# A change to a kernel

A Trainium2 kernel in raw Bass. Each change is traced through the code before it is run; then its result is given, and at the end why.

## The inputs

From the reference program:

~~~python
kernel_name = 'mk_adj_preln_d2_adj_r2_e12f38'
~~~

The reference program's inputs, by name, type and shape:

~~~text
x: float32 [10000, 128]
adj: float32 [10000, 10000]
L0_gnn_item_feat: float32 [10000, 128]
L0_gnn_W_item: float32 [128, 128]
L0_gnn_b_item: float32 [128]
L0_gnn_W_user: float32 [128, 128]
L0_gnn_b_user: float32 [128]
L1_gnn_gcn_w: float32 [128, 128]
L1_gnn_gcn_b: float32 [128]
L1_gnn_ln_g: float32 [128]
L1_gnn_ln_b: float32 [128]
L1_gnn_w_in: float32 [128, 512]
L1_gnn_conv_w: float32 [256, 4]
L1_gnn_conv_b: float32 [256]
L1_gnn_w_xp: float32 [256, 40]
L1_gnn_w_dt: float32 [8, 256]
L1_gnn_b_dt: float32 [256]
L1_gnn_A_log: float32 [256, 16]
L1_gnn_D_skip: float32 [256]
L1_gnn_w_out: float32 [256, 128]
~~~

## The kernel

This version passes the check below. Parts that the changes do not touch are left out, as marked.

~~~python
from contextlib import ExitStack
import concourse.bass as bass
from concourse import mybir
ALU = mybir.AluOpType
ACT = mybir.ActivationFunctionType
F32 = mybir.dt.float32
BF16 = mybir.dt.bfloat16
F32R = mybir.dt.float32r
CONSTS = 7
P = 128
D = 128
NODES = 10000
CW = 512
NC = -(-NODES // CW)
LASTW = NODES - (NC - 1) * CW
FULL = NODES // P
REST = NODES - FULL * P
GT = 3
NG = FULL // GT
RING = 5
FEAT_LOADS = 4
SPLIT = 6
STEPS = 16
NS = 16
DI = 256
HALF = DI // P
RANK = 8
TAPS = 4
EPS = 1e-5
FRONT_ACT = ["h", "square", "lnvar", "rstd", "norm", "norm_hi", "xc0", "xc1", "tap0", "tap1", "z0", "z1",
             "xabs", "xexp", "xln", "xsig", "dt_signed", "bc_hi", "bc_mid",
             "raw0", "abs0", "raw1", "abs1", "dexp", "dln", "zabs", "zexp", "zln", "zsig"]
FRONT_DVE = ["centre", "scaled", "norm_lo", "conv0", "conv1", "conv2", "conv3", "conv4", "conv5", "xmin",
             "dt_pair", "bc_rest", "bc_low", "one_e", "dt", "zmin"]
FRONT_POOL = ["u", "lost", "log", "dtu", "gate"]
FRONT_PE = ["gcn", "mean", "var", "xc0", "xc1", "z0", "z1", "dbc", "dt0", "dt1"]
class Count:
    def __init__(self, i, a, b):
        self.i, self.a, self.b = i, a, b
    def __add__(self, n):
        return Count(self.i, self.a, self.b + n)
    def __sub__(self, n):
        return Count(self.i, self.a, self.b - n)
    def __mul__(self, n):
        return Count(self.i, self.a * n, self.b * n)
def val(c):
    if isinstance(c, Count):
        assert c.b > 0, "a wait that isn't above zero in the first turn"
        return c.i * c.a + c.b if c.b else c.i * c.a
    return c
def act_at(c, name):
    return c * len(FRONT_ACT) + FRONT_ACT.index(name) + 1
def dve_at(c, name):
    return c * len(FRONT_DVE) + FRONT_DVE.index(name) + 1
def pool_at(c, name):
    return c * len(FRONT_POOL) + FRONT_POOL.index(name) + 1
def pe_at(c, name):
    return c * len(FRONT_PE) + FRONT_PE.index(name) + 1
def known(c, least):
    return c is not None and (not isinstance(c, int) or c >= least)
def row_tiles(w):
    return [(r, min(P, w - r * P)) for r in range(-(-w // P))]
def row_parts(w):
    whole, rest = divmod(w, P)
    return [(P, 0, whole)] + ([(rest, whole, whole + 1)] if rest else [])
def gnn_mamba(nc, adj_main, adj_last, adj_rest, x, featT, w_itemT, b_item, w_userT, b_user,
              gcn_w, gcn_b, ln_g, ln_b, w_in, conv_w, conv_b, w_xp, w_dt4, dt_rule, b_dt, A_log, D_skip, w_out, out):
    with ExitStack() as ctx:
        sbuf_start = nc.sbuf_base
        def sem(name):
            return ctx.enter_context(nc.semaphore(name))
        x1_dram = nc.dram_tensor("x1_dram", (NODES, D), F32, kind="Internal").ap()
        ctx.enter_context(nc.sbuf_tensor("all_sbuf", [P, (nc.sbuf_usable_end - nc.sbuf_base) // 4 - 32], F32))
        top = {"both": -(-sbuf_start // 32) * 32}
        def place(where, name, shape, dt=F32):
            size = 2 if dt == BF16 else 4
            for n in shape[1:]:
                size *= n
            t = nc.alloc_sbuf_tensor_at(name, shape, dt, offset=top[where])
            top[where] += -(-size // 32) * 32
            assert top[where] <= nc.sbuf_usable_end, (name, top[where] - nc.sbuf_usable_end)
            return t
        def both(name, shape, dt=F32):
            return place("both", name, shape, dt)
        adjb = both("adjb", [P, RING + 1, GT, CW])
        adjr = both("adjr", [REST, 2, CW])
        node_h = both("node_h", [P, (FULL + 1) * D])
        ident = both("ident", [P, P])
        mean_w = both("mean_w", [P, P])
        gcn_w_s = both("gcn_w_s", [P, D])
        w_in_hi = both("w_in_hi", [P, 2 * DI], F32R)
        w_in_lo = both("w_in_lo", [P, 2 * DI], F32R)
# ... lines 93 to 119 left out
        def rows4(name):
            return place("layer0", name, [P, CW])
# ... lines 122 to 125 left out
        aggT = agg_w[:, :]
        item_raw = [agg_w, x1_w]
        w_in_raw = user_w
        small_raw = userT
        w_itemT_s = place("layer0", "w_itemT_s", [P, D])
        w_userT_s = place("layer0", "w_userT_s", [P, D])
        bias_b = place("layer0", "bias_b", [P, 2, D])
        def pair(name):
            return place("layer1", name, [P, HALF, CW])
        pick = place("layer1", "pick", [P, 2 * NS, P], BF16)
        u = [pair(f"u{k}") for k in range(2)]
        dt = [pair(f"dt{k}") for k in range(2)]
        dtu = [pair(f"dtu{k}") for k in range(2)]
        gate = [pair(f"gate{k}") for k in range(2)]
        ta, tb, gh = pair("ta"), pair("tb"), pair("gh")
        g_s, h_s = gh[:, 0, :], gh[:, 1, :]
        norm_hi = place("layer1", "norm_hi", [P, CW], F32R)
        norm_lo = place("layer1", "norm_lo", [P, CW], F32R)
        parts = [place("layer1", f"parts{k}", [P, CW], BF16) for k in range(2)]
        rest_s = place("layer1", "rest_s", [P, CW])
        dt_pair = place("layer1", "dt_pair", [4 * RANK, CW], F32R)
        x1_in = place("layer1", "x1_in", [P, CW])[:, :].rearrange("p (r d) -> p r d", d=D)
        xc = place("layer1", "xc", [P, HALF, CW + TAPS - 1])
        decay = [pair(f"decay{k}") for k in range(2)]
        drive = [pair(f"drive{k}") for k in range(4)]
        hist = [pair(f"hist{k}") for k in range(2)]
        ysum = [pair(f"ysum{k}") for k in range(2)]
        def bank(name):
            return ctx.enter_context(nc.psum_tensor(name, [P, CW], F32))
        acc = [bank(f"acc{i}") for i in range(2)]
# ... lines 156 to 165 left out
        item_kept = sem("item_kept")
        item_split = sem("item_split")
        slot_in = [sem(f"adj_in{i}") for i in range(RING + 1)]
        rest_in = sem("rest_in")
        group_used = sem("group_used")
        tile_used = sem("tile_used")
        adj_hi_ready = sem("adj_hi_ready")
        adj_split = sem("adj_split")
        item_hi_ready = sem("item_hi_ready")
        item_rest_ready = sem("item_rest_ready")
        w_in_raw_in = sem("w_in_raw_in")
        weights_hi = sem("weights_hi")
        weights_lo = sem("weights_lo")
        pick_cleared = sem("pick_cleared")
        pick_ready = sem("pick_ready")
        acc_full = sem("acc_full")
        acc_read = sem("acc_read")
        x_loaded = sem("x_loaded")
        user_bn = sem("user_bn")
# ... lines 185 to 199 left out
        node_ready = sem("node_ready")
# ... lines 201 to 204 left out
        front_dve = sem("front_dve")
# ... lines 206 to 224 left out
        def width(c):
            return LASTW if isinstance(c, int) and c == NC - 1 else CW
        def slot_of(g):
            return (g % RING, g // RING) if g < NG - 1 else (RING, 0)
        TURNS = [(NG - 1) // RING] * RING + [1]
        def rounds(fori, one_round):
            def at(f):
                one_round(*[k if 0 <= k < NC else None for k in (f + 1, f, f - 1, f - 2)], f % 2)
            for f in range(-1, 4):
                at(f)
            with fori(0, (NC - 6) // 2) as i:
                for k in range(2):
                    one_round(Count(i, 2, 5 + k), Count(i, 2, 4 + k), Count(i, 2, 3 + k), Count(i, 2, 2 + k), k)
            for f in range(NC - 2, NC + 2):
                at(f)
        def chunks0(fori, one_chunk):
            for c in range(3):
                one_chunk(c, c % 2)
            with fori(0, (NC - 4) // 2) as i:
                one_chunk(Count(i, 2, 3), 1)
                one_chunk(Count(i, 2, 4), 0)
            one_chunk(NC - 1, (NC - 1) % 2)
        item_banks = b_all + c_all
        def items_at(g, all_so_far):
            return [k for k in range(NC) if (4 * k // GT <= g if all_so_far else 4 * k // GT == g)]
        def scan_index(s, f, n):
            return (s, n) if n < NS else (f, n - NS)
        def settled(engine):
            engine.wait_ge(consts, CONSTS)
        @block.sync
        def _(sp):
            def load_feat(k):
                cut = NC // FEAT_LOADS * 4 * P
                e = min((k + 1) * cut, NODES)
                sp.dma_start(node_h[:, k * cut:e], featT[:, k * cut:e]).then_inc(feat_in[k], 16)
            sp.dma_start(w_itemT_s[:, :], w_itemT).then_inc(weights_in, 16)
            load_feat(0)
            sp.dma_start(small_raw[0:1, DI:DI + D], b_item.rearrange("(a n) -> a n", a=1)).then_inc(weights_in, 16)
            sp.dma_start(small_raw[0:1, DI + D:DI + 2 * D], b_user.rearrange("(a n) -> a n", a=1)).then_inc(weights_in, 16)
            sp.dma_start(w_userT_s[:, :], w_userT).then_inc(weights_in, 16)
            sp.dma_start(small_raw[0:4 * RANK, 0:DI], w_dt4).then_inc(weights_in, 16)
            sp.dma_start(dt_rule_c[:, :], dt_rule).then_inc(weights_in, 16)
            sp.dma_start(w_in_raw[:, :], w_in).then_inc(w_in_raw_in, 16)
# ... lines 268 to 305 left out
            def chunk0(c, par):
                for g in range(NG):
                    if not known(c, 1) and g in (1, 6, 13):
                        load_feat((0, 1, 6, 13).index(g))
                    load_adj(0, c, g, par)
                    if g == 18 and known(c, 1):
                        store_x1(c - 1)
                    if g == 0:
                        load_x(c, par)
# ... lines 315 to 343 left out
            def store_out(t, par):
                sp.wait_ge(out_ready, val(t + 1))
                w = width(t)
                if w == CW:
                    sp.dma_start(out[bass.ds(val(t * CW), CW), :].rearrange("(r p) d -> p r d", p=P), x1_in
                                 ).then_inc(out_stored, 16)
                else:
                    whole = w // P * P
                    sp.dma_start(out[t * CW:t * CW + whole, :].rearrange("(r p) d -> p r d", p=P),
                                 x1_in[:, 0:w // P, :]).then_inc(out_stored, 16)
                    sp.dma_start(out[t * CW + whole:NODES, :], x1_in[0:w - whole, w // P, :]
                                 ).then_inc(out_stored, 16)
            def one_round(a, f, s, t, par):
                for g in range(NG):
                    if a is not None:
                        load_adj(1, a, g, 1 - par)
                    if t is not None and g == 2:
                        load_x1(t, par)
                    if t is not None and g == 18:
                        store_out(t, par)
                    if f is None and s is None and t is None and g == 16:
                        store_x1(NC - 1)
                        sp.wait_ge(x1_stored, (NC + 1) * 16)
# ... lines 367 to 369 left out
        def _(pool):
# ... lines 371 to 379 left out
            for k in range(NC):
                n_ = min(4, FULL - 4 * k)
                at_ = slice(4 * k * D, (4 * k + n_) * D)
                pool.wait_ge(item_hi_ready, k + 1)
                nc.gpsimd.tensor_tensor(item_lo[:, at_], item_raw[k % 2][:, 0:n_ * D], item_hi[:, at_].bitcast(F32),
                                        ALU.subtract).then_inc(item_split, 1)
            ld = [(gcn_w_s[:, :], gcn_w),
                  (w_out_s[:, :, :], w_out.rearrange("(h p) d -> p h d", p=P)),
# ... lines 388 to 398 left out
            for dst, src in ld:
                pool.dma_start(dst, src).then_inc(weights1_in, 16)
            def add_up(s, n, par):
                if s is None or n == 0:
                    return
                pool.wait_ge(weighed, val(s * NS + (n + 1)))
                if n > 1:
                    pool.wait_ge(summed, val(s * (NS - 1) + (n - 1)))
                w = width(s)
                y = ysum[par][:, :, 0:w]
                nc.gpsimd.tensor_tensor(y, y, drive[n % 4][:, :, 0:w], ALU.add).then_inc(summed, 1)
            def one_round(a, f, s, t, par):
                if f is None and s is None and t is None:
                    pool.wait_ge(acc_full, NC)
                    nc.gpsimd.memset(pick[:, :, :], 0.0).then_inc(pick_cleared, 1)
                    for k in range(3):
                        pool.wait_ge(pick_cleared, k + 1)
                        nc.gpsimd.affine_select(out=pick[:, :, :], in_=pick[:, :, :], compare_op=ALU.not_equal,
                                                fill=1.0, base=-32 * (k + 1), pattern=[[-1, 2 * NS], [0, P]],
                                                channel_multiplier=1).then_inc(pick_cleared if k < 2 else pick_ready, 1)
                for n in range(STEPS):
                    if n == 0:
                        add_up(t, NS - 1, par)
                    elif f is None or n not in (8, 12, 14):
                        add_up(s, n - 1, 1 - par)
                    if t is not None and n == 3:
                        pool.wait_ge(skip_added, val(t * 2 + 2))
                        pool.wait_ge(front_pool, val(pool_at(t, "gate")))
                        w = width(t)
                        y = ysum[par][:, :, 0:w]
                        nc.gpsimd.tensor_tensor(y, y, gate[par][:, :, 0:w], ALU.mult).then_inc(gated, 1)
                    if f is None:
                        continue
                    w = width(f)
                    if n == 8:
                        pool.wait_ge(front_act, val(act_at(f, "xsig")))
                        nc.gpsimd.tensor_tensor(u[par][:, :, 0:w], u[par][:, :, 0:w], ta[:, :, 0:w],
                                                ALU.mult).then_inc(front_pool, 1)
                        add_up(s, n - 1, 1 - par)
                    if n == 12:
                        pool.wait_ge(front_dve, val(dve_at(f, "one_e")))
                        pool.wait_ge(front_act, val(act_at(f, "dln")))
                        nc.gpsimd.tensor_tensor(gh[:, :, 0:w], ta[:, :, 0:w], gh[:, :, 0:w],
                                                ALU.subtract).then_inc(front_pool, 1)
                        pool.wait_ge(front_pool, val(pool_at(f, "lost")))
                        nc.gpsimd.tensor_tensor(tb[:, :, 0:w], tb[:, :, 0:w], gh[:, :, 0:w],
                                                ALU.add).then_inc(front_pool, 1)
                        add_up(s, n - 1, 1 - par)
                    if n == 14:
                        pool.wait_ge(front_dve, val(dve_at(f, "dt")))
                        if known(f, 2):
                            pool.wait_ge(drive_ready, val((f - 1) * NS))
                        nc.gpsimd.tensor_tensor(dtu[par][:, :, 0:w], dt[par][:, :, 0:w], u[par][:, :, 0:w],
                                                ALU.mult).then_inc(front_pool, 1)
                        add_up(s, n - 1, 1 - par)
                    if n == 15:
                        pool.wait_ge(front_act, val(act_at(f, "zsig")))
                        nc.gpsimd.tensor_tensor(gate[par][:, :, 0:w], gate[par][:, :, 0:w], ta[:, :, 0:w],
                                                ALU.mult).then_inc(front_pool, 1)
            rounds(pool.Fori, one_round)
        @block.scalar
        def _(act):
# ... lines 461 to 468 left out
            def item_part1(k):
                n_ = min(4, FULL - 4 * k)
                act.wait_ge(item_kept, k + 1)
                nc.scalar.activation(item_hi[:, 4 * k * D:(4 * k + n_) * D], item_raw[k % 2][:, 0:n_ * D],
                                     ACT.Copy).then_inc(item_hi_ready, 1)
            def take_lnv(k, w, stat, count):
                act.wait_ge(stat, val(count))
                for rows, a, b in row_parts(w):
                    ins = nc.scalar.activation(lnv[0:rows, k, a:b], moments[0:rows, k, a:b, 1], ACT.Ln,
                                               bias=eps_c[0:rows, :])
                return ins
            def take_rstd(k, w, lnv_done, count):
                act.wait_ge(lnv_done, val(count))
                for rows, a, b in row_parts(w):
                    ins = nc.scalar.activation(rstd4[0:rows, k, a:b], lnv[0:rows, k, a:b], ACT.Exp, scale=-0.5)
                return ins
            def normed(k, w, src, shift_done, count, write):
                act.wait_ge(shift_done, val(count))
                for r, rows in row_tiles(w):
                    ins = nc.scalar.activation(write(r, rows), src[0:rows, r, :], ACT.Relu,
                                               bias=nmr4[0:rows, k, r:r + 1], scale=rstd4[0:rows, k, r:r + 1])
                return ins
            def keep_acc(c, cc, par, dst):
                w = width(c)
                act.wait_ge(acc_full, val(cc + 1))
                return nc.scalar.activation(dst[:, 0:w], acc[par][:, 0:w], ACT.Copy)
            def node_rows(c):
                node = node_h[:, :].rearrange("p (t d) -> p t d", d=D)
                if isinstance(c, int):
                    write = lambda r, rows: node[0:rows, c * 4 + r, :]
                else:
                    write = lambda r, rows: node_h[0:rows, bass.ds(val(c * CW + r * D), D)]
                normed(1, width(c), x1_s, x1_shift, c + 1, write).then_inc(node_ready, 1)
            def split_hi(c, g, w):
                slot, turn = slot_of(g)
                act.wait_ge(slot_in[slot], val((c * TURNS[slot] + turn + 1) * 16))
                for j in range(GT):
                    t = g * GT + j
                    if t >= SPLIT or known(c, 1):
                        act.wait_ge(tile_used, val(c * FULL + t - SPLIT + 1))
                    nc.scalar.activation(adj_hi[:, t % SPLIT, 0:w], adjb[:, slot, j, 0:w], ACT.Copy
                                         ).then_inc(adj_hi_ready, 1)
            def chunk0(c, par):
                w = width(c)
                for g in range(NG):
# ... lines 514 to 534 left out
                    if g == 17:
                        if known(c, 1):
                            act.wait_ge(rows_done, val(c))
                        act.wait_ge(userT_done, val(c + 1))
                        nc.scalar.activation(userT[:, 0:w], misc[1][:, 0:w], ACT.Copy).then_inc(userT_kept, 1)
                    if known(c, 1) and g == 19:
                        node_rows(c - 1)
# ... lines 542 to 546 left out
            def decays(c, m, par):
                if c is None:
                    return
                if m == 0:
                    act.wait_ge(front_dve, val(dve_at(c, "dt")))
                if m >= 2 or known(c, 1):
                    act.wait_ge(scanned, val(c * NS + (m - 1)))
                w = width(c)
                for h in range(HALF):
                    ins = nc.scalar.activation(decay[m % 2][:, h, 0:w], dt[par][:, h, 0:w], ACT.Exp,
                                               scale=Aneg_c[:, h, m:m + 1])
                ins.then_inc(decay_ready, 1)
            def keep_state(c, m):
                if c is None:
                    return
                act.wait_ge(scanned, val(c * NS + (m + 1)))
                w = width(c)
                nc.scalar.activation(state[:, m, :], hist[m % 2][:, :, w - 1], ACT.Copy).then_inc(state_kept, 1)
            def one_round(a, f, s, t, par):
                if f is None and s is None and t is None:
                    act.wait_ge(rows_done, NC - 1)
                    keep_acc(NC - 1, NC - 1, (NC - 1) % 2, aggT).then_inc(acc_read, 1)
                    take_lnv(1, LASTW, x1_stat, NC).then_inc(x1_lnv, 1)
                    take_rstd(1, LASTW, x1_lnv, NC).then_inc(x1_rstd, 1)
                    node_rows(NC - 1)
                    return
                for n in range(STEPS):
                    c, m = scan_index(s, f, n + 1)
                    if n + 1 < NS:
                        decays(c, m, 1 - par)
                    c, m = (t, NS - 1) if n == 0 else (s, n - 1)
                    keep_state(c, m)
                    if f is None:
                        continue
                    w = width(f)
                    if n == 0:
                        if known(f, 1):
# ... lines 584 to 589 left out
                    if n == 2:
                        act.wait_ge(front_dve, val(dve_at(f, "centre")))
                        nc.scalar.activation(g_s[:, 0:w], h_s[:, 0:w], ACT.Square).then_inc(front_act, 1)
                    if n == 3:
# ... lines 594 to 598 left out
                    if n == 4:
                        act.wait_ge(front_dve, val(dve_at(f, "scaled")))
                        nc.scalar.activation(h_s[:, 0:w], h_s[:, 0:w], ACT.Identity, bias=ln_b_c[:, :],
                                             scale=ln_g_c[:, :]).then_inc(front_act, 1)
                        act.wait_ge(front_act, val(act_at(f, "norm")))
                        nc.scalar.activation(norm_hi[:, 0:w], h_s[:, 0:w], ACT.Copy).then_inc(front_act, 1)
                    if n == 5:
                        for h in range(HALF):
# ... lines 607 to 674 left out
        def _(dve):
# ... lines 676 to 696 left out
            def stat_ops(k, w, src):
                for r, rows in row_tiles(w):
                    ins = nc.vector.bn_stats(stats[0:rows, k, r, :], src[0:rows, r, :])
                return ins
            def aggr_ops(k, w):
                for r, rows in row_tiles(w):
                    ins = nc.vector.bn_aggr(moments[0:rows, k, r, :], stats[0:rows, k, r, :])
                return ins
            def shift_ops(k, w):
                for rows, a, b in row_parts(w):
                    ins = nc.vector.scalar_tensor_tensor(out=nmr4[0:rows, k, a:b], in0=moments[0:rows, k, a:b, 0],
                                                         scalar=-1.0, in1=rstd4[0:rows, k, a:b],
                                                         op0=ALU.mult, op1=ALU.mult)
                return ins
            def rows_bias(c):
                dve.wait_ge(rows_done, val(c + 1))
                if known(c, 1):
                    dve.wait_ge(x1_stored, val(c * 16))
                    dve.wait_ge(node_ready, val(c))
                m = misc[0][:, :].rearrange("p (r d) -> p r d", d=D)
                for rows, a, b in row_parts(width(c)):
                    ins = nc.vector.tensor_tensor(x1_s[0:rows, a:b, :], m[0:rows, a:b, :],
                                                  bias_b[0:rows, 1:2, :].broadcast_to([rows, b - a, D]), ALU.add)
                ins.then_inc(rows_biased, 1)
            def rows_x1(c, par):
                dve.wait_ge(rows_biased, val(c + 1))
                for rows, a, b in row_parts(width(c)):
                    ins = nc.vector.scalar_tensor_tensor(out=x1_s[0:rows, a:b, :], in0=x1_s[0:rows, a:b, :],
                                                         scalar=0.0, in1=x_in[par][0:rows, a:b, :],
                                                         op0=ALU.max, op1=ALU.add)
                ins.then_inc(x1_ready, 1)
            def rows_stats(c):
                dve.wait_ge(x1_ready, val(c + 1))
                stat_ops(1, width(c), x1_s).then_inc(x1_bn, 1)
            def rows_moments(c):
                settled(dve)
                dve.wait_ge(x1_bn, val(c + 1))
                aggr_ops(1, width(c)).then_inc(x1_stat, 1)
            def rows_shift(c):
                dve.wait_ge(x1_rstd, val(c + 1))
                shift_ops(1, width(c)).then_inc(x1_shift, 1)
            def split_lo(c, g, w):
                slot, _ = slot_of(g)
                for j in range(GT):
                    t = g * GT + j
                    dve.wait_ge(adj_hi_ready, val(c * FULL + t + 1))
                    nc.vector.tensor_tensor(adj_lo[:, t % SPLIT, 0:w], adjb[:, slot, j, 0:w],
                                            adj_hi[:, t % SPLIT, 0:w].bitcast(F32), ALU.subtract
                                            ).then_inc(adj_split, 1)
# ... lines 746 to 776 left out
            def drives(c, m, par):
                if c is None:
                    return
                dve.wait_ge(b_spread, val(c * NS + (m + 1)))
                if m == 0:
                    dve.wait_ge(front_pool, val(pool_at(c, "dtu")))
                if m >= 4 or known(c, 1):
                    dve.wait_ge(scanned, val(c * NS + (m - 3)))
                if m >= 5:
                    dve.wait_ge(summed, val(c * (NS - 1) + (m - 4)))
                elif m < 4 and known(c, 1):
                    dve.wait_ge(summed, val((c - 1) * (NS - 1) + (m + 12)))
                w = width(c)
                nc.vector.tensor_tensor(drive[m % 4][:, :, 0:w], dtu[par][:, :, 0:w],
                                        b_all[m % 2][:, None, 0:w].broadcast_to([P, HALF, w]),
                                        ALU.mult).then_inc(drive_ready, 1)
            def scans(c, m):
                if c is None:
                    return
                w = width(c)
                dve.wait_ge(decay_ready, val(c * NS + (m + 1)))
                dve.wait_ge(drive_ready, val(c * NS + (m + 1)))
                if m >= 2 or known(c, 1):
                    dve.wait_ge(weighed, val(c * NS + (m - 1)))
                    dve.wait_ge(state_kept, val(c * NS + (m - 1)))
                for h in range(HALF):
                    ins = nc.vector.tensor_tensor_scan(hist[m % 2][:, h, 0:w], decay[m % 2][:, h, 0:w],
                                                       drive[m % 4][:, h, 0:w], state[:, m, h:h + 1],
                                                       ALU.mult, ALU.add)
                ins.then_inc(scanned, 1)
# ... lines 807 to 813 left out
                if m == 0:
                    dst = ysum[par]
                    if known(c, 2):
                        dve.wait_ge(projected, val(c - 1))
                nc.vector.tensor_tensor(dst[:, :, 0:w], hist[m % 2][:, :, 0:w],
                                        c_all[m % 2][:, None, 0:w].broadcast_to([P, HALF, w]),
                                        ALU.mult).then_inc(weighed, 1)
            def one_round(a, f, s, t, par):
                if f is None and s is None and t is None:
                    rows_bias(NC - 1)
                    rows_x1(NC - 1, (NC - 1) % 2)
                    rows_stats(NC - 1)
                    rows_moments(NC - 1)
                    rows_shift(NC - 1)
                    dve.wait_ge(node_ready, NC)
                    nc.vector.memset(xc[:, :, 0:TAPS - 1], 0.0).then_inc(conv_tail, 1)
                    dve.wait_ge(x1_stored, (NC + 1) * 16)
                    return
                for n in range(STEPS):
                    if n + 1 < NS:
                        drives(s, n + 1, 1 - par)
                    scans(s, n)
                    if n == 0:
                        weighs(t, NS - 1, par)
                    else:
                        weighs(s, n - 1, 1 - par)
                    if t is not None and n == 2:
                        w = width(t)
                        dve.wait_ge(summed, val((t + 1) * (NS - 1)))
# ... lines 843 to 858 left out
                    if n == 2:
                        dve.wait_ge(front_pe, val(pe_at(f, "mean")))
                        nc.vector.tensor_tensor(h_s[:, 0:w], h_s[:, 0:w], misc[1][:, 0:w],
                                                ALU.subtract).then_inc(front_dve, 1)
                    if n == 3:
                        dve.wait_ge(front_act, val(act_at(f, "rstd")))
                        nc.vector.tensor_tensor(h_s[:, 0:w], h_s[:, 0:w], g_s[:, 0:w],
                                                ALU.mult).then_inc(front_dve, 1)
                    if n == 4:
                        dve.wait_ge(front_act, val(act_at(f, "norm_hi")))
                        nc.vector.tensor_tensor(norm_lo[:, 0:w], h_s[:, 0:w], norm_hi[:, 0:w].bitcast(F32),
                                                ALU.subtract).then_inc(front_dve, 1)
                    if n == 6:
                        dve.wait_ge(front_act, val(act_at(f, "tap1")))
                        for k in range(TAPS - 1):
                            for h in range(HALF):
                                j = k * HALF + h
                                if j >= HALF:
                                    dve.wait_ge(front_dve, val(dve_at(f, f"conv{j - HALF}")))
                                nc.vector.scalar_tensor_tensor(
                                    out=u[par][:, h, 0:w], in0=xc[:, h, k:k + w], scalar=conv_w_c[:, h, k:k + 1],
                                    in1=u[par][:, h, 0:w], op0=ALU.mult, op1=ALU.add).then_inc(front_dve, 1)
                        dve.wait_ge(front_dve, val(dve_at(f, "conv5")))
                        nc.vector.tensor_copy(xc[:, :, 0:TAPS - 1], xc[:, :, w:w + TAPS - 1]).then_inc(conv_tail, 1)
                    if n in (8, 15):
                        x_, src = ("x", u) if n == 8 else ("z", gate)
                        dve.wait_ge(front_act, val(act_at(f, x_ + "ln")))
                        nc.vector.scalar_tensor_tensor(out=ta[:, :, 0:w], in0=src[par][:, :, 0:w], scalar=0.0,
                                                       in1=ta[:, :, 0:w], op0=ALU.min,
                                                       op1=ALU.subtract).then_inc(front_dve, 1)
                    if n == 10:
                        dve.wait_ge(front_act, val(act_at(f, "bc_hi")))
                        nc.vector.scalar_tensor_tensor(out=dt_pair[:, 0:w], in0=misc[0][0:4 * RANK, 0:w],
                                                       scalar=dt_rule_c[:, 0:1], in1=rest_s[0:4 * RANK, 0:w],
                                                       op0=ALU.mult, op1=ALU.add).then_inc(front_dve, 1)
                        nc.vector.tensor_tensor(rest_s[64:128, 0:w], misc[0][64:128, 0:w], parts[par][64:128, 0:w],
                                                ALU.subtract).then_inc(front_dve, 1)
                    if n == 11:
                        dve.wait_ge(front_act, val(act_at(f, "bc_mid")))
                        nc.vector.tensor_tensor(parts[par][96:128, 0:w], rest_s[96:128, 0:w], parts[par][96:128, 0:w],
                                                ALU.subtract).then_inc(front_dve, 1)
                        dve.wait_ge(front_act, val(act_at(f, "dexp")))
                        nc.vector.tensor_scalar(gh[:, :, 0:w], ta[:, :, 0:w], 1.0, -1.0, ALU.add,
                                                ALU.add).then_inc(front_dve, 1)
                    if n == 13:
                        dve.wait_ge(front_pool, val(pool_at(f, "log")))
                        nc.vector.scalar_tensor_tensor(out=dt[par][:, :, 0:w], in0=dt[par][:, :, 0:w], scalar=0.0,
                                                       in1=tb[:, :, 0:w], op0=ALU.max,
                                                       op1=ALU.add).then_inc(front_dve, 1)
                    if n == STEPS - 1:
                        drives(f, 0, par)
            rounds(dve.Fori, one_round)
        @block.tensor
        def _(pe):
# ... lines 913 to 920 left out
            def item_products(k):
                pe.wait_ge(feat_in[k // (NC // FEAT_LOADS)], 16)
                if k >= 4:
                    pe.wait_ge(item_kept, k - 3)
                for t in range(4 * k, min(4 * k + 4, FULL + 1)):
                    rows = P if t < FULL else REST
                    ins = nc.tensor.matmul(item_banks[k % 4][0:rows, (t % 4) * D:(t % 4 + 1) * D],
                                           node_h[:, t * P:t * P + rows], w_itemT_s[:, :], start=True, stop=True)
                ins.then_inc(item_done, 1)
            for k in range(3):
                item_products(k)
            def products(layer, c, par, step):
# ... lines 933 to 936 left out
                for t in range(FULL * step // STEPS, FULL * (step + 1) // STEPS):
# ... lines 938 to 940 left out
                    if layer == 0:
                        if isinstance(c, int) and c == 0 and t % 4 == 0:
                            if t // 4 + 3 < NC:
                                item_products(t // 4 + 3)
                            pe.wait_ge(item_split, t // 4 + 1)
                        pe.wait_ge(adj_split, val(cc * FULL + t + 1))
                        hi, lo = adj_hi[:, t % SPLIT, 0:w], adj_lo[:, t % SPLIT, 0:w]
                        nc.tensor.matmul(acc[par][:, 0:w], item_lo[:, cols], hi, start=(t == 0), stop=False)
                        nc.tensor.matmul(acc[par][:, 0:w], item_hi[:, cols], lo, start=False, stop=False)
                        ins = nc.tensor.matmul(acc[par][:, 0:w], item_hi[:, cols], hi, start=False, stop=False)
                        ins.then_inc(tile_used, 1)
                    else:
                        if j == 0:
                            pe.wait_ge(slot_in[slot], val((cc * TURNS[slot] + turn + 1) * 16))
                            if isinstance(c, int) and c == 0:
                                pe.wait_ge(node_ready, ((g + 1) * GT - 1) // 4 + 1)
                        ins = nc.tensor.matmul(acc[par][:, 0:w], node_h[:, cols], adjb[:, slot, j, 0:w],
                                               start=(t == 0), stop=False)
                        if j == GT - 1:
                            ins.then_inc(group_used, 1)
                if step == STEPS - 1:
                    if layer == 0 and isinstance(c, int) and c == 0:
                        pe.wait_ge(item_rest_ready, 1)
                    pe.wait_ge(rest_in, val((cc + 1) * 16))
                    if layer == 1 and isinstance(c, int) and c == 0:
                        pe.wait_ge(node_ready, NC)
                    rest = item_rest[:, :] if layer == 0 else node_h[0:REST, FULL * D:(FULL + 1) * D]
                    nc.tensor.matmul(acc[par][:, 0:w], rest, adjr[:, par, 0:w],
                                     start=False, stop=True).then_inc(acc_full, 1)
            def turn_rows(c, par):
                w = width(c)
                pe.wait_ge(acc_read, val(c + 1))
                pe.wait_ge(userT_kept, val(c + 1))
                if known(c, 1):
                    pe.wait_ge(rows_biased, val(c))
                for r, rows in row_tiles(w):
                    o = misc[0][0:rows, r * D:(r + 1) * D]
                    nc.tensor.matmul(o, aggT[:, r * P:r * P + rows], ident[:, :], start=True, stop=False)
                    ins = nc.tensor.matmul(o, userT[:, r * P:r * P + rows], w_userT_s[:, :], start=False,
                                           stop=True)
                ins.then_inc(rows_done, 1)
# ... lines 982 to 994 left out
                        ins.then_inc(userT_done, 1)
            chunks0(pe.Fori, chunk0)
            def in_product(q, w):
                o, cols = misc[q % HALF][:, 0:w], slice(q * P, (q + 1) * P)
                nc.tensor.matmul(o, w_in_lo[:, cols], norm_hi[:, 0:w], start=True, stop=False)
                nc.tensor.matmul(o, w_in_hi[:, cols], norm_lo[:, 0:w], start=False, stop=False)
                return nc.tensor.matmul(o, w_in_hi[:, cols], norm_hi[:, 0:w], start=False, stop=True)
            def spread(c, m, dst, sel, par, done):
                w = width(c)
                nc.tensor.matmul(dst[m % 2][:, 0:w], pick[:, sel + m, :], parts[par][:, 0:w], start=True,
                                 stop=True).then_inc(done, 1)
            def one_round(a, f, s, t, par):
                for n in range(STEPS):
                    if s is not None:
                        if n >= 2 or known(s, 1):
                            pe.wait_ge(weighed, val(s * NS + (n - 1)))
                        spread(s, n, c_all, NS, 1 - par, c_spread)
                    c, m = scan_index(s, f, n + 2)
                    if c is not None and not (n + 2 >= NS and f is None):
                        if m == 0:
                            pe.wait_ge(front_dve, val(dve_at(c, "bc_low")))
                            if not known(c, 1):
                                pe.wait_ge(pick_ready, 1)
# ... lines 1018 to 1079 left out
_INS = ["adj_main", "adj_last", "adj_rest", "x", "featT", "w_itemT", "b_item", "w_userT", "b_user", "gcn_w", "gcn_b",
# ... lines 1081 to 1085 left out
    top = FULL * P
# ... lines 1087 to 1104 left out
def kernel(**inputs):
    import concourse.bacc as bacc
    from concourse.bass_utils import run_bass_kernel_spmd
    nc = bacc.Bacc("TRN2", target_bir_lowering=False, num_devices=1)
    arrays = laid_out(inputs)
    args = [nc.dram_tensor(f"in_{k}", arrays[k].shape, F32, kind="ExternalInput").ap() for k in _INS]
    out = nc.dram_tensor("out_rows", (NODES, D), F32, kind="ExternalOutput").ap()
    gnn_mamba(nc, *args, out)
    r = run_bass_kernel_spmd(nc, [{f"in_{k}": arrays[k] for k in _INS}], core_ids=[0])
    return r.results[0]["out_rows"]
~~~

## The check

Each version is built for the chip and then run in the instruction-level simulator with its race detector on. The run must end, and the outputs must be finite and agree with the reference within bounds. A version can fail by a data race, a semaphore race, a deadlock, NaN or inf, wrong values, a read of memory that it has not written, or a refusal by the build. The simulator fills memory that was never written with NaN and refuses most reads of bytes that still belong to an earlier tile.

## Change 1, to the kernel above

~~~diff
--- before.py
+++ after.py
@@ -20,6 +20,9 @@
 RING = 5
 FEAT_LOADS = 4
 SPLIT = 6
+SPLIT1 = list(range(2, NG, 3))
+BY_DVE = SPLIT1[1::4]
+BY_POOL = [g for g in SPLIT1 if g not in BY_DVE]
 STEPS = 16
 NS = 16
 DI = 256
@@ -72,14 +75,18 @@
         x1_dram = nc.dram_tensor("x1_dram", (NODES, D), F32, kind="Internal").ap()
         ctx.enter_context(nc.sbuf_tensor("all_sbuf", [P, (nc.sbuf_usable_end - nc.sbuf_base) // 4 - 32], F32))
         top = {"both": -(-sbuf_start // 32) * 32}
+        start = {}
         def place(where, name, shape, dt=F32):
             size = 2 if dt == BF16 else 4
             for n in shape[1:]:
                 size *= n
+            start[name] = top[where]
             t = nc.alloc_sbuf_tensor_at(name, shape, dt, offset=top[where])
             top[where] += -(-size // 32) * 32
             assert top[where] <= nc.sbuf_usable_end, (name, top[where] - nc.sbuf_usable_end)
             return t
+        def over(other, skip, name, shape, dt):
+            return nc.alloc_sbuf_tensor_at(name, shape, dt, offset=start[other] + skip)
         def both(name, shape, dt=F32):
             return place("both", name, shape, dt)
         adjb = both("adjb", [P, RING + 1, GT, CW])
@@ -132,18 +139,23 @@
         bias_b = place("layer0", "bias_b", [P, 2, D])
         def pair(name):
             return place("layer1", name, [P, HALF, CW])
-        pick = place("layer1", "pick", [P, 2 * NS, P], BF16)
+        pick = place("layer1", "pick", [P, 2 * NS], BF16)
+        node_hi = place("layer1", "node_hi", [P, len(SPLIT1), GT * D], F32R)
+        node_lo = over("node_h", 0, "node_lo", [P, (FULL + 1) * D], F32R)
+        adj1_hi = place("layer1", "adj1_hi", [P, 2, GT, CW], F32R)
+        adj1_lo = over("adjb", 0, "adj1_lo", [P, RING + 1, GT, CW], F32R)
         u = [pair(f"u{k}") for k in range(2)]
         dt = [pair(f"dt{k}") for k in range(2)]
         dtu = [pair(f"dtu{k}") for k in range(2)]
         gate = [pair(f"gate{k}") for k in range(2)]
         ta, tb, gh = pair("ta"), pair("tb"), pair("gh")
+        half_bytes = 4 * CW
         g_s, h_s = gh[:, 0, :], gh[:, 1, :]
-        norm_hi = place("layer1", "norm_hi", [P, CW], F32R)
-        norm_lo = place("layer1", "norm_lo", [P, CW], F32R)
+        norm_hi = over("tb", 0, "norm_hi", [P, CW], F32R)
+        norm_lo = over("tb", half_bytes, "norm_lo", [P, CW], F32R)
         parts = [place("layer1", f"parts{k}", [P, CW], BF16) for k in range(2)]
-        rest_s = place("layer1", "rest_s", [P, CW])
-        dt_pair = place("layer1", "dt_pair", [4 * RANK, CW], F32R)
+        rest_s = over("gh", 0, "rest_s", [P, CW], F32)
+        dt_pair = over("gh", half_bytes, "dt_pair", [4 * RANK, CW], F32R)
         x1_in = place("layer1", "x1_in", [P, CW])[:, :].rearrange("p (r d) -> p r d", d=D)
         xc = place("layer1", "xc", [P, HALF, CW + TAPS - 1])
         decay = [pair(f"decay{k}") for k in range(2)]
@@ -172,6 +184,11 @@
         adj_hi_ready = sem("adj_hi_ready")
         adj_split = sem("adj_split")
         item_hi_ready = sem("item_hi_ready")
+        node_hi_ready = sem("node_hi_ready")
+        node_split = sem("node_split")
+        adj1_hi_ready = sem("adj1_hi_ready")
+        adj1_split_dve = sem("adj1_split_dve")
+        adj1_split_pool = sem("adj1_split_pool")
         item_rest_ready = sem("item_rest_ready")
         w_in_raw_in = sem("w_in_raw_in")
         weights_hi = sem("weights_hi")
@@ -244,6 +261,19 @@
                 one_chunk(Count(i, 2, 3), 1)
                 one_chunk(Count(i, 2, 4), 0)
             one_chunk(NC - 1, (NC - 1) % 2)
+        def split_steps(n):
+            return [g for g in SPLIT1 if max(g * GT * STEPS // FULL - 1, 0) == n]
+        def second_part1(engine, compute, a, n, mine, done):
+            if a is None:
+                return
+            w = width(a)
+            for g in split_steps(n):
+                if g in mine:
+                    engine.wait_ge(adj1_hi_ready, val(a * len(SPLIT1) + (SPLIT1.index(g) + 1)))
+                    slot, _ = slot_of(g)
+                    compute.tensor_tensor(adj1_lo[:, slot, :, 0:w], adjb[:, slot, :, 0:w],
+                                          adj1_hi[:, SPLIT1.index(g) % 2, :, 0:w].bitcast(F32), ALU.subtract
+                                          ).then_inc(done, 1)
         item_banks = b_all + c_all
         def items_at(g, all_so_far):
             return [k for k in range(NC) if (4 * k // GT <= g if all_so_far else 4 * k // GT == g)]
@@ -410,13 +440,14 @@
             def one_round(a, f, s, t, par):
                 if f is None and s is None and t is None:
                     pool.wait_ge(acc_full, NC)
-                    nc.gpsimd.memset(pick[:, :, :], 0.0).then_inc(pick_cleared, 1)
+                    nc.gpsimd.memset(pick[:, :], 0.0).then_inc(pick_cleared, 1)
                     for k in range(3):
                         pool.wait_ge(pick_cleared, k + 1)
-                        nc.gpsimd.affine_select(out=pick[:, :, :], in_=pick[:, :, :], compare_op=ALU.not_equal,
-                                                fill=1.0, base=-32 * (k + 1), pattern=[[-1, 2 * NS], [0, P]],
+                        nc.gpsimd.affine_select(out=pick[:, :], in_=pick[:, :], compare_op=ALU.not_equal,
+                                                fill=1.0, base=-32 * (k + 1), pattern=[[-1, 2 * NS]],
                                                 channel_multiplier=1).then_inc(pick_cleared if k < 2 else pick_ready, 1)
                 for n in range(STEPS):
+                    second_part1(pool, nc.gpsimd, a, n, BY_POOL, adj1_split_pool)
                     if n == 0:
                         add_up(t, NS - 1, par)
                     elif f is None or n not in (8, 12, 14):
@@ -562,15 +593,39 @@
                 act.wait_ge(scanned, val(c * NS + (m + 1)))
                 w = width(c)
                 nc.scalar.activation(state[:, m, :], hist[m % 2][:, :, w - 1], ACT.Copy).then_inc(state_kept, 1)
+            def first_part1(a, n):
+                if a is None:
+                    return
+                w = width(a)
+                for g in split_steps(n):
+                    k = SPLIT1.index(g)
+                    slot, turn = slot_of(g)
+                    act.wait_ge(slot_in[slot], val(((a + NC) * TURNS[slot] + (turn + 1)) * 16)
+                                if isinstance(a, Count) else ((a + NC) * TURNS[slot] + turn + 1) * 16)
+                    if k >= 2:
+                        act.wait_ge(group_used, val(a * NG + (SPLIT1[k - 2] + 1)))
+                    elif known(a, 1):
+                        act.wait_ge(group_used, val((a - 1) * NG + (SPLIT1[k - 2] + 1)))
+                    nc.scalar.activation(adj1_hi[:, k % 2, :, 0:w], adjb[:, slot, :, 0:w], ACT.Copy
+                                         ).then_inc(adj1_hi_ready, 1)
             def one_round(a, f, s, t, par):
                 if f is None and s is None and t is None:
                     act.wait_ge(rows_done, NC - 1)
                     keep_acc(NC - 1, NC - 1, (NC - 1) % 2, aggT).then_inc(acc_read, 1)
+                    for k, g in enumerate(SPLIT1):
+                        act.wait_ge(node_ready, ((g + 1) * GT - 1) // 4 + 1)
+                        nc.scalar.activation(node_hi[:, k, :], node_h[:, g * GT * D:(g + 1) * GT * D], ACT.Copy
+                                             ).then_inc(node_hi_ready, 1)
+                    for n in range(2):
+                        first_part1(a, n)
                     take_lnv(1, LASTW, x1_stat, NC).then_inc(x1_lnv, 1)
                     take_rstd(1, LASTW, x1_lnv, NC).then_inc(x1_rstd, 1)
                     node_rows(NC - 1)
+                    for n in range(2, STEPS):
+                        first_part1(a, n)
                     return
                 for n in range(STEPS):
+                    first_part1(a, n)
                     c, m = scan_index(s, f, n + 1)
                     if n + 1 < NS:
                         decays(c, m, 1 - par)
@@ -820,6 +875,13 @@
                                         ALU.mult).then_inc(weighed, 1)
             def one_round(a, f, s, t, par):
                 if f is None and s is None and t is None:
+                    for k, g in enumerate(SPLIT1):
+                        cols = slice(g * GT * D, (g + 1) * GT * D)
+                        dve.wait_ge(node_hi_ready, k + 1)
+                        nc.vector.tensor_tensor(node_lo[:, cols], node_h[:, cols], node_hi[:, k, :].bitcast(F32),
+                                                ALU.subtract).then_inc(node_split, 1)
+                    for n in range(2):
+                        second_part1(dve, nc.vector, a, n, BY_DVE, adj1_split_dve)
                     rows_bias(NC - 1)
                     rows_x1(NC - 1, (NC - 1) % 2)
                     rows_stats(NC - 1)
@@ -828,8 +890,11 @@
                     dve.wait_ge(node_ready, NC)
                     nc.vector.memset(xc[:, :, 0:TAPS - 1], 0.0).then_inc(conv_tail, 1)
                     dve.wait_ge(x1_stored, (NC + 1) * 16)
+                    for n in range(2, STEPS):
+                        second_part1(dve, nc.vector, a, n, BY_DVE, adj1_split_dve)
                     return
                 for n in range(STEPS):
+                    second_part1(dve, nc.vector, a, n, BY_DVE, adj1_split_dve)
                     if n + 1 < NS:
                         drives(s, n + 1, 1 - par)
                     scans(s, n)
@@ -949,6 +1014,22 @@
                         nc.tensor.matmul(acc[par][:, 0:w], item_hi[:, cols], lo, start=False, stop=False)
                         ins = nc.tensor.matmul(acc[par][:, 0:w], item_hi[:, cols], hi, start=False, stop=False)
                         ins.then_inc(tile_used, 1)
+                    elif g in SPLIT1:
+                        k = SPLIT1.index(g)
+                        if j == 0:
+                            if g in BY_DVE:
+                                pe.wait_ge(adj1_split_dve, val(c * len(BY_DVE) + (BY_DVE.index(g) + 1)))
+                            else:
+                                pe.wait_ge(adj1_split_pool, val(c * len(BY_POOL) + (BY_POOL.index(g) + 1)))
+                            if isinstance(c, int) and c == 0:
+                                pe.wait_ge(node_split, k + 1)
+                        hi, lo = adj1_hi[:, k % 2, j, 0:w], adj1_lo[:, slot, j, 0:w]
+                        feat_hi = node_hi[:, k, j * D:(j + 1) * D]
+                        nc.tensor.matmul(acc[par][:, 0:w], node_lo[:, cols], hi, start=False, stop=False)
+                        nc.tensor.matmul(acc[par][:, 0:w], feat_hi, lo, start=False, stop=False)
+                        ins = nc.tensor.matmul(acc[par][:, 0:w], feat_hi, hi, start=False, stop=False)
+                        if j == GT - 1:
+                            ins.then_inc(group_used, 1)
                     else:
                         if j == 0:
                             pe.wait_ge(slot_in[slot], val((cc * TURNS[slot] + turn + 1) * 16))
@@ -1001,7 +1082,7 @@
                 return nc.tensor.matmul(o, w_in_hi[:, cols], norm_hi[:, 0:w], start=False, stop=True)
             def spread(c, m, dst, sel, par, done):
                 w = width(c)
-                nc.tensor.matmul(dst[m % 2][:, 0:w], pick[:, sel + m, :], parts[par][:, 0:w], start=True,
+                nc.tensor.matmul(dst[m % 2][:, 0:w], pick[:, sel + m:sel + m + 1].broadcast_to([P, P]), parts[par][:, 0:w], start=True,
                                  stop=True).then_inc(done, 1)
             def one_round(a, f, s, t, par):
                 for n in range(STEPS):
~~~

### Trace

1. The hunks in order.
- Constants: `SPLIT1`, `BY_DVE`, `BY_POOL`.
- Placement: `start` and `over`.
- Buffers: `pick` shrinks to [P, 32]. `node_hi` and `adj1_hi` are new. `node_lo` lies over `node_h`, and `adj1_lo` over `adjb`. `norm_hi` and `norm_lo` lie over `tb`, and `rest_s` and `dt_pair` over `gh`.
- Five new semaphores.
- Helpers `split_steps` and `second_part1`.
- Pool: 2-D `pick`, plus the second part in each step.
- ACT: `first_part1`, and the `node_hi` copies in the opening round.
- DVE: `node_lo` subtractions, then second parts placed before and after the last x1 rows in the opening round.
- PE: a branch with three matmuls for split groups, and a broadcast `pick` column in `spread`.

2. Constants. FULL = 78, NG = 26, NC = 20. `SPLIT1` = [2, 5, 8, 11, 14, 17, 20, 23]. `BY_DVE` = [5, 17] and `BY_POOL` = [2, 8, 11, 14, 20, 23]. `split_steps` uses g*48//78 - 1: g=2 gives 0, g=5 gives 240//78 - 1 = 2, then 3, 5, 7, 9, 11 and 13. Every group gets a step below 16.

3. Space. The growth is 12288 + 12288 - 8128 - 4096 - 2048 - 2048 = 8256 bytes. The printed "both" buffers take 87040 bytes and the new layer1 118880, 205920 together. The rest of "both" is in left-out lines, so the total cannot be formed.

4. Do the `tb` overlays collide? ACT writes `norm_hi` after `scaled`(f), whose count lies past `dt`(f-1), the last reader of `tb`. PE reads both halves for xc0 to z1. In `FRONT_ACT`, z1 precedes the dt softplus entries, and `dln` comes last of those. The printed order holds; the exact writers of `tb` on ACT are partly left out.

5. Do the `gh` overlays collide? `g_s` is last read by `scaled` at n=3 and `h_s` by `norm_lo` at n=4. `rest_s` and `dt_pair` are in use at n=10 and 11. `one_e` rewrites `gh` after waiting for `dexp`, which follows raw1 and so the PE reads of `dt_pair`. Its own engine's `bc_low` reads `rest_s` just before. The Trainium skill describes the VectorE queue as strict FIFO, and this is a read followed by a write, not a read of fresh data.

6. `node_hi` and `adj1_hi` overlay layer0 memory. ACT writes them after `keep_acc(NC - 1, ...)`, which waits for `acc_full` 20, so every layer 0 product is done. The order of buffers in layer0 is left out. `node_lo` is an in-place subtraction after `node_hi_ready` k+1. PE waits `node_split` k+1 for chunk 0.

7. Ring of `adj1_hi`: for k ≥ 2, ACT waits `group_used` a*26 + SPLIT1[k-2] + 1. For k = 2, a = 0 that is 3, raised when PE finishes group 2. For k = 0, a = 1 it is 21, group 20 of chunk 0. The new PE branch still increments `group_used` at j = 2, so the count stays one per group.

8. Split counts: PE waits `c * 2 + index + 1` for DVE and `c * 6 + index + 1` for Pool, matching one increment per group. For chunk 0, group 5 the wait is `adj1_split_dve` ≥ 1. Operands are SBUF only on Pool, and the F32R outputs are written under F32R names. `pick` rows had a zero-step pattern over P before, so the broadcast column holds the same values.

9. Opening round, a = 0, ACT: eight `node_hi` copies need `node_ready` up to 71//4+1 = 18, and 19 have been produced. Then `first_part1` for n = 0 and 1 handles group 2. Next come lnv, rstd, `node_rows(19)`, then group 5 and later. Pool handles group 2 from `adj1_hi_ready` 1, so PE can pass group 2.

10. Opening round, DVE: `node_lo` parts, then `second_part1` for n in range(2), which contains no DVE group since group 5 has step 2. Then the x1 rows, `dve.wait_ge(node_ready, NC)`, the memset, and `dve.wait_ge(x1_stored, (NC + 1) * 16)`, which is 336. Only after that does `for n in range(2, STEPS)` reach group 5. Who brings `x1_stored` to 336?

11. SP's layer 0 calls `store_x1(c - 1)` up to c = 19, so chunk 18 is the last there. Chunk 19's store is in `one_round` under `g == 16`: `store_x1(NC - 1)`. The loop first runs `load_adj(1, a, g, 1 - par)` for g = 0 to 16. So the value 336 cannot arrive before SP has passed the loads of groups 10 and 15.

12. `slot_of(5)` = (0, 1) and `slot_of(10)` = (0, 2): both use slot 0. The body of `load_adj` is left out, but group 10's load must not overwrite slot 0 until PE has used group 5, which is `group_used` ≥ 6. Without such a wait, the existing PE read of the slot would already be unordered with the DMA in a version that passes.

13. PE increments `group_used` for group 5 only after `pe.wait_ge(adj1_split_dve, 1)`. That increment comes from DVE's `second_part1` for group 5, behind `x1_stored` ≥ 336. The chain closes: DVE waits for SP's store, SP at g = 10 waits for PE's group 5, and PE waits for DVE. Nobody else increments `adj1_split_dve`. Before the change PE needed nothing from DVE for layer 1's groups beyond node rows, so DVE could sit at that wait while SP advanced to 16.

14. Could timing break the cycle? Six slots exist, but slot 5 serves only group 25, so SP can run ahead at most to group 9 while group 5 is unused. It needs 16. No schedule escapes. Where PE runs `turn_rows(19)` is left out, but even at the earliest point the cycle remains.

15. Ranking: the three-engine cycle occurs in the first layer 1 chunk on every schedule. The space total and the layer0 overlays are only open, with nothing printed against them. The expected outcome is a hang with DVE at `x1_stored`, SP at the load of group 10 and PE at group 5.

Verdict before the run: it deadlocks (chance of passing: 4 in 100).

### Result

The version deadlocked.

~~~text
DeadlockException: Deadlock detected!
simulate(): machine quiescent with 15 timeline(s) still parked — deadlock:
  Core 0: SP waits for PE, PE waits for DVE, DVE waits for SP.
  The program has branches, so an instruction said to be still to come may never run.
  Core 0: SP is stuck at I-876 (DMACopy, kernel.py:329): group_used (Sem119) is 5 and must be >= 6. PE I-12168 (Matmult, kernel.py:1030) 
~~~

## Trying a fix

Step 13 found this fault. SP's wait at I-876, `group_used` at 5 needing 6, is its missing group 5; the message is cut at PE's line. The repair must run DVE's group 5 split before its `x1_stored` wait, while keeping that wait before the next round.

~~~diff
--- before.py
+++ after.py
@@ -890,7 +890,7 @@
                     dve.wait_ge(node_ready, NC)
                     nc.vector.memset(xc[:, :, 0:TAPS - 1], 0.0).then_inc(conv_tail, 1)
-                    dve.wait_ge(x1_stored, (NC + 1) * 16)
                     for n in range(2, STEPS):
                         second_part1(dve, nc.vector, a, n, BY_DVE, adj1_split_dve)
+                    dve.wait_ge(x1_stored, (NC + 1) * 16)
                     return
                 for n in range(STEPS):
~~~

Group 5 then needs only ACT's first part, so PE reaches `group_used` 6 and SP can go on to its store at g = 16. Group 17 is loaded after that store, which needs nothing more from DVE. The splits write only slots in `adjb`, not bytes awaiting the store. No count changes. The remaining risk is a race in the layer 0 and layer 1 overlays, whose order is left out, or a hidden wait in a later round. Chance of passing: 77 in 100.

The patched version failed with a data race.

~~~text
RaceCondition: Single-core race (core 0)
WRITE(gh_107) without proper synchronization with prior op READ(rest_s_112) which is DVE instruction #2010, but this WRITE is only synchronized with DVE instructions through #2009.
Prior Instruction I-7477 : DVE TensorTensor wait:S[front_act]>=19 out=[dt.bfloat16@parts0_110_set+49152:[[512, 32], [1, 512]]] in=[dt.float32@rest_s_112_set+49152:[[512, 32], [1, 512]], dt.bfloat16@parts0_110_set+49152:[[512, 32], [1, 512]]] op=AluOpType.subtract  update:S[front_dve]++1
[cut]
~~~

### A second try, on top of the first

The deadlock is gone: the run reached chunk 0's front, and a fault hidden behind it shows. The prior instruction I-7477 waits for `front_act` 19, which is `bc_mid`, and writes `parts0`: it is `bc_low`, the 13th `front_dve` increment. It reads `rest_s`, DVE instruction 2010. The racing write to `gh` fits `one_e`, the next printed DVE operation; its own line is cut. DVE is synchronized only through 2009, since `dexp` does not depend on `bc_low`. Step 5 dismissed this case as queue order. The change laid `rest_s` over `gh` without a completion wait. The repair must wait for `bc_low` before `one_e`. Of the other printed DVE overlay writes, `dt_pair` and `bc_rest` follow the `conv5` wait, and `norm_lo` is ordered through `scaled` and `norm_hi`.

~~~diff
--- before.py
+++ after.py
@@ -964,4 +964,5 @@
                                                 ALU.subtract).then_inc(front_dve, 1)
                         dve.wait_ge(front_act, val(act_at(f, "dexp")))
+                        dve.wait_ge(front_dve, val(dve_at(f, "bc_low")))
                         nc.vector.tensor_scalar(gh[:, :, 0:w], ta[:, :, 0:w], 1.0, -1.0, ALU.add,
                                                 ALU.add).then_inc(front_dve, 1)
~~~

The wait asks for 13 in chunk 0 and 16 more in each later chunk, exactly what `bc_low` raises just before on the same queue, so it cannot block and changes no count. It also covers the earlier DVE uses of `rest_s` and `dt_pair`. The remaining risk is another race over `tb` or `gh`, where ACT's accesses are left out, or one in a later chunk that this failure hid. Chance of passing: 80 in 100.

The patched version passed the check.

The last run confirms both orders together: no deadlock and no race in the simulator, while the patched version was not run on a chip. The first patch alone ended the deadlock. The second adds the missing order and cures the race. It keeps the whole change. That `dexp` does not depend on `bc_low` was read across left-out ACT lines; the race bears it out.

## Why change 1 failed

The deadlock is decided by a rule from the code: an in-order engine stream may not wait for an event that depends on its own later instruction. Before the change PE needed no DVE split in layer 1, so the store wait was harmless. A chip would hang too, since the semaphore waits themselves form the cycle.

The second fault has another rule: the race detector does not take queue order as proof that an earlier compute instruction's read on the Vector engine is complete before a later compute instruction on that engine overwrites those bytes. The Trainium skill's Vector engine page says that a next instruction that is not held may start before the pipeline has emptied. By the same page's model, which it says no vendor document describes, `one_e` would be held here: `bc_low` starts at partition 96 and `one_e` at partition 0. A chip may thus never show this race. The order asked for by the check is a wait on the reader's completion count, directly or through another engine, or an explicit drain, and that does not rest on where the operands start. Before the change `rest_s` had bytes of its own, so `one_e` had no such read to respect.

The trace in hindsight. The forecast was right and by the right cause. Steps 10 to 13 decided it, and the message confirms the `group_used` wait that step 12 inferred for the left-out `load_adj`.

Step 5 closed wrongly: "The Trainium skill describes the VectorE queue as strict FIFO, and this is a read followed by a write". Queue order is not the completion that the check asks for. The run with only the moved wait failed with a race between that read and the write to `gh`, and the patched version, which adds the `bc_low` wait, passed. It plays no part in the deadlock, which hid it.

The sums in step 3 (87040, 118880, growth 8256) recount correctly. Steps 4, 6 and 12 rested partly on left-out lines.

To carry over. When work is added to an engine's stream that another engine now waits for, list every wait standing before it on that stream and follow each one's producer, here through the ring of `adjb` slots, to see whether it needs the new work. When a buffer is laid over another, look for a completion wait between the last read and the next write even where both are on one engine.
